# A change to a kernel

A Trainium2 kernel in raw Bass. Each change is traced through the code before it is run; then its result is given, and at the end why.

## The inputs

The reference program's inputs, by name, type and shape:

~~~text
x: float32 [2048, 512]
adj: float32 [2048, 2048]
L0_gnn_W_seq: float32 [512, 512]
L0_gnn_a1: float32 [32]
L0_gnn_a2: float32 [32]
L0_gnn_W_out: float32 [512, 512]
L0_gnn_b_out: float32 [512]
L0_ffn_gate: float32 [8, 512]
L0_ffn_corr_bias: float32 [8]
L0_ffn_w1: float32 [8, 256, 256]
L0_ffn_w2: float32 [8, 256, 256]
L0_ffn_fc1_w: float32 [256, 512]
L0_ffn_fc2_w: float32 [512, 256]
L0_ffn_up_w: float32 [2048, 512]
L0_ffn_down_w: float32 [512, 2048]
~~~

## The kernel

This version passes the check below. Parts that the changes do not touch are left out, as marked.

~~~python
from contextlib import ExitStack
import concourse.bass as bass
from concourse import mybir
f32 = mybir.dt.float32
f16 = mybir.dt.float16
f8 = mybir.dt.float8e4
f32r = mybir.dt.float32r
u8 = mybir.dt.uint8
u32 = mybir.dt.uint32
ALU = mybir.AluOpType
ACT = mybir.ActivationFunctionType
AX = mybir.AxisListType
P = 128
N = 2048
D = 512
H = 16
DH = D // H
T = N // P
# ... lines 19 to 22 left out
IC = 1024
IT = IC // P
NIC = N // IC
# ... lines 26 to 29 left out
E, LAT, INTER, SH = 8, 256, 256, 2048
TC = 512
NC_ = N // TC
TT = TC // P
KL, KI, FS = LAT // P, INTER // P, SH // P
EPS = 1e-5
ALPHA = 0.2
STEEP = 2.0 ** 60
ONE8, NEG8 = 56, 184
VTOP = 2.0 ** 14
def build(nc, x, adjT, w_seq, a1, a2, w_out, b_out, gateT, corr, w1T, w2T, fc1T, fc2T, upT, downT,
          ident_in, lower_in, out):
    s1_dram = nc.dram_tensor("s1_rows", (H, N), f32, kind="Internal").ap()
    x1_dram = nc.dram_tensor("x1_rows", (N, D), f32, kind="Internal").ap()
    w_dram = nc.dram_tensor("expert_weight_rows", (E, N), f32, kind="Internal").ap()
    ctx = ExitStack()
    with ctx:
        def sem(name):
            return ctx.enter_context(nc.semaphore(name))
        bank = [ctx.enter_context(nc.psum_tensor(f"bank{i}", [P, 512], f32)) for i in range(8)]
        SB0 = -(-nc.sbuf_base // 32) * 32
        def place(name, off, shape, dt=f32):
            return nc.alloc_sbuf_tensor_at(name, [P] + shape, dt, offset=SB0 + 4 * off)[:]
        WORDS = (nc.sbuf_usable_end - SB0) // 4
        O_ARENA = T * H * W1
        hid_t = place("hid", 0, [O_ARENA])
        arena = place("arena", O_ARENA, [WORDS - O_ARENA])
        def at(off, words, dt=f32):
            v = arena[:, off - O_ARENA:off - O_ARENA + words]
            return v if dt == f32 else v.bitcast(dt)
        O_ADJ, O_V, O_M, O_VS, O_VT, O_S1B, O_SUM = O_ARENA, 16640, 24832, 41216, 43328, 44384, 46432
        O_SMALL = O_SUM + 4 * IT * WD
        adj8 = at(O_ADJ, 8192, f8).rearrange("p (j i) -> p j i", j=T)
        adjw = at(O_ADJ, 8192, u32).rearrange("p (j i) -> p j i", j=T)
        x_sb = at(O_M, 8192).rearrange("p (t d) -> p t d", t=T)
        xnT = at(O_M + 8192, 8192).rearrange("p (k n) -> p k n", k=KD)
        m8 = at(O_M, 16384, f8).rearrange("p (b j i) -> p b j i", b=MB, j=T)
        mu8 = at(O_M, 16384, u8).rearrange("p (b j i) -> p b j i", b=MB, j=T)
        mw = at(O_M, 16384, u32).rearrange("p (b j i) -> p b j i", b=MB, j=T)
        adj_in = hid_t[:, 0:AB * N].rearrange("p (b i) -> p b i", b=AB)
        wseq_sb = hid_t[:, AB * N:AB * N + KD * D].rearrange("p (k n) -> p k n", k=KD)
# ... lines 71 to 76 stand in the diff
        sums = at(O_SUM, 2 * IT * WD).rearrange("p (b t c) -> p b t c", b=2, t=IT)
        scaled = at(O_SUM + 2 * IT * WD, 2 * IT * WD).rearrange("p (b t c) -> p b t c", b=2, t=IT)
        sT = at(O_SUM, N)[0:2 * H, :]
        top = [O_SMALL]
        def small(words, dt=f32):
            top[0] += words
# ... lines 83 to 89 stand in the diff
        bval = small(T * H).rearrange("p (t h) -> p t h", t=T)
        nval = small(T * H).rearrange("p (t h) -> p t h", t=T)
        zval = small(T * H).rearrange("p (t h) -> p t h", t=T)
        zneg = small(T * H).rearrange("p (t h) -> p t h", t=T)
        neg_s2 = small(H * T).rearrange("p (h t) -> p h t", h=H)
        step_bias = small(H * T).rearrange("p (h t) -> p h t", h=H)
        bias_now = small(2 * T).rearrange("p (b t) -> p b t", b=2)
        coef = small(H * T * 2).rearrange("p (h t c) -> p h t c", h=H, t=T)
        wa = small(KD * 2 * H).rearrange("p (k s) -> p k s", k=KD)
        a_sb = small(2 * DH).rearrange("p (s d) -> p s d", s=2)
        stat6 = small(T * 6).rearrange("p (t c) -> p t c", t=T)
        mv = small(T * 2).rearrange("p (t c) -> p t c", t=T)
        std = small(T)
        rstd = small(T)
        vmx = small(T)
        tops = small(H + 1)
        topr = small(H + 1)
        gfac = small(4)
        x_loaded = [sem(f"x_loaded{g}") for g in range(4)]
        adj_loaded = [sem(f"adj_loaded{g}") for g in range(AB)]
        consts_loaded, wseq_loaded = sem("consts_loaded"), sem("wseq_loaded")
        dve_step, act_step = sem("dve_step"), sem("act_step")
        wa_ready, var_ready, std_ready, xn_ready = sem("wa_ready"), sem("var_ready"), sem("std_ready"), sem("xn_ready")
        xt_in_psum, xt_copied, seq_in_psum, v_copied = sem("xt_in_psum"), sem("xt_copied"), sem("seq_in_psum"), sem("v_copied")
        s_in_psum = sem("s_in_psum")
# ... lines 115 to 121 stand in the diff
        DEG_BANK = [bank[0], bank[1], bank[7], bank[6]]
        def setup_loads(sp):
            for g in range(4):
                sp.dma_start(x_sb[:, 4 * g:4 * g + 4, :],
                             x[512 * g:512 * g + 512, :].rearrange("(t p) d -> p t d", p=P)
                             ).then_inc(x_loaded[g], 16)
            for g in range(4):
                sp.wait_ge(x_loaded[g], 16)
            for n in range(T):
                if n >= AB:
                    sp.wait_ge(adj_cast, n - AB + 1)
                sp.dma_start(adj_in[:, n % AB, :], adjT[n * P:(n + 1) * P, :]).then_inc(adj_loaded[n % AB], 16)
        def setup_act(act):
            act.dma_start(ident, ident_in[:, :]).then_inc(consts_loaded, 16)
            act.dma_start(a_sb[:, 0, :], a1[None, :].to_broadcast([P, DH])).then_inc(consts_loaded, 16)
            act.dma_start(a_sb[:, 1, :], a2[None, :].to_broadcast([P, DH])).then_inc(consts_loaded, 16)
            act.dma_start(wseq_sb, w_seq.rearrange("(k p) n -> p k n", p=P)).then_inc(wseq_loaded, 16)
            def copy_xt(g):
                for t in range(4 * g, 4 * g + 4):
                    act.wait_ge(xt_in_psum, t + 1)
                    nc.scalar.copy(xnT[:, :, t * P:(t + 1) * P],
                                   bank[t % 2][:, :].rearrange("p (k n) -> p k n", k=KD)).then_inc(xt_copied, 1)
            def copy_v(*tiles):
                for t in tiles:
                    act.wait_ge(seq_in_psum, t + 1)
                    nc.scalar.copy(v_sb[:, t, :], SEQ_BANK[t % 4][:, :]).then_inc(v_copied, 1)
            def root(g):
                act.wait_ge(var_ready, g + 1)
                nc.scalar.activation(std[:, 4 * g:4 * g + 4], std[:, 4 * g:4 * g + 4], ACT.Sqrt).then_inc(std_ready, 1)
            root(0)
            for g in range(4):
                copy_xt(g)
                if g == 0:
                    root(1)
                copy_v(g)
                if g < 2:
                    root(g + 2)
            for c in range(4):
                act.wait_ge(st_in_psum, c + 1)
                nc.scalar.copy(sT[:, c * 512:(c + 1) * 512], bank[4 + 3 * (c % 2)][0:2 * H, :]).then_inc(st_copied, 1)
            act.wait_ge(st_copied, 4)
            act.dma_start(s1_dram[:, :], sT[0:H, :]).then_inc(s1_stored, 16)
            act.wait_ge(expin_ready, 1)
            nc.scalar.activation(coef.rearrange("p h t c -> p t h c")[:, :, :, 0], zval, ACT.Exp)
            nc.scalar.activation(coef.rearrange("p h t c -> p t h c")[:, :, :, 1], zneg, ACT.Exp)
            nc.scalar.activation(bval, nval, ACT.Exp).then_inc(act_step, 1)
            act.wait_ge(act_step, 1)
            nc.scalar.activation(nval, nval, ACT.Exp, scale=ALPHA).then_inc(exp_ready, 1)
            act.wait_ge(s1_stored, 16)
            for k in range(2):
# ... lines 172 to 178 stand in the diff
                last = nc.gpsimd.tensor_tensor(wa_tmp[:, k].rearrange("p k h d -> p (k h) d"), wseq_sb.rearrange("p k (h d) -> p (k h) d", d=DH),
                                        a_sb[:, k:k + 1, :].to_broadcast([P, KD * H, DH]), ALU.mult)
            last.then_inc(wa_step, 1)
            half = DH // 2
            steps = 1
            rows = wa_tmp.rearrange("p s k h d -> p (s k h) d")
            while half > 1:
                pool.wait_ge(wa_step, steps)
                nc.gpsimd.tensor_tensor(rows[:, :, 0:half], rows[:, :, 0:half], rows[:, :, half:2 * half],
                                        ALU.add).then_inc(wa_step, 1)
                steps += 1
                half //= 2
            pool.wait_ge(wa_step, steps)
# ... lines 192 to 200 stand in the diff
                steps[0] += 1
                ins.then_inc(dve_step, 1)
                dve.wait_ge(dve_step, steps[0])
            def layer_norm(g):
                dve.wait_ge(x_loaded[g], 16)
                tiles = range(4 * g, 4 * g + 4)
                for t in tiles:
                    last = nc.vector.bn_stats(stat6[:, t, :], x_sb[:, t, :])
                step(last)
                for t in tiles:
                    last = nc.vector.bn_aggr(mv[:, t, :], stat6[:, t, :])
                step(last)
                nc.vector.tensor_scalar(std[:, 4 * g:4 * g + 4], mv[:, 4 * g:4 * g + 4, 1], EPS, None,
                                        ALU.add).then_inc(var_ready, 1)
                dve.wait_ge(std_ready, g + 1)
                step(nc.vector.reciprocal(rstd[:, 4 * g:4 * g + 4], std[:, 4 * g:4 * g + 4]))
                for t in tiles:
                    nc.vector.tensor_scalar(x_sb[:, t, :], x_sb[:, t, :], mv[:, t, 0:1], rstd[:, t:t + 1],
                                            ALU.subtract, ALU.mult).then_inc(xn_ready, 1)
            def cast_adjacency(*tiles):
                for t in tiles:
                    dve.wait_ge(adj_loaded[t % AB], 16 * (t // AB + 1))
                    nc.vector.tensor_scalar(adj8[:, t, :], adj_in[:, t % AB, :], -1.0, None, ALU.mult,
                                            saturate=False).then_inc(adj_cast, 1)
            def largest_v(*tiles):
                for t in tiles:
                    dve.wait_ge(v_copied, t + 1)
                    last = nc.vector.reduce_max(vmx[:, t:t + 1], v_sb[:, t, :], AX.X, apply_absolute_value=True)
                return last
            for g in range(4):
                layer_norm(g)
            cast_adjacency(0, 1, 2, 3, 4, 5)
            dve.wait_ge(s_in_psum, 1)
            nc.vector.tensor_copy(s_nat, bank[0][:, :].rearrange("p (t s) -> p t s", t=T)).then_inc(s_copied, 1)
            dve.wait_ge(s_copied, 1)
            nc.vector.reduce_max(tops[:, 0:H], s_nat[:, :, H:].rearrange("p t h -> p h t"), AX.X).then_inc(tops_ready, 1)
            nc.vector.tensor_scalar(neg_s2, s_nat[:, :, H:].rearrange("p t h -> p h t"), -1.0, None, ALU.mult)
            nc.vector.tensor_scalar(step_bias, s_nat[:, :, H:].rearrange("p t h -> p h t"), STEEP, None, ALU.mult)
            dve.wait_ge(topr_ready, 1)
            topb = topr[:, None, 0:H].to_broadcast([P, T, H])
            step(nc.vector.tensor_tensor(zval, s_nat[:, :, 0:H], topb, ALU.add))
# ... lines 242 to 246 left out
            def scale_columns():
                step(largest_v(14, 15))
                nc.vector.reduce_max(tops[:, H:H + 1], vmx, AX.X).then_inc(tops_ready, 1)
                dve.wait_ge(topr_ready, 2)
                step(nc.vector.tensor_scalar(gfac[:, 0:1], topr[:, H:H + 1], 1.0, None, ALU.max))
# ... lines 252 to 255 left out
                step(nc.vector.tensor_scalar(bval, bval, gfac[:, 2:3], None, ALU.mult))
                nc.vector.tensor_scalar(nval, nval, gfac[:, 3:4], None, ALU.mult).then_inc(bn_ready, 1)
            def apply_empty_rows(chunks):
                for c in chunks:
                    words = slice(c * P, (c + 1) * P)
                    dve.wait_ge(deg_in_psum, c + 1)
                    step(nc.vector.tensor_scalar(flag8[:, c * 512:(c + 1) * 512], DEG_BANK[c][:, :], 0.0, float(NEG8),
                                                 ALU.is_equal, ALU.mult))
                    step(nc.vector.tensor_tensor(adjw[:, :, words], adjw[:, :, words],
                                                 flagw[:, None, words].to_broadcast([P, T, P]), ALU.bitwise_or))
            return cast_adjacency, largest_v, scale_columns, apply_empty_rows
        def setup_pe(pe):
            def transpose(g):
                for t in range(4 * g, 4 * g + 4):
                    pe.wait_ge(xn_ready, t + 1)
                    if t >= 2:
                        pe.wait_ge(xt_copied, t - 1)
                    for k in range(KD):
                        last = nc.tensor.transpose(bank[t % 2][:, k * P:(k + 1) * P], x_sb[:, t, k * P:(k + 1) * P], ident)
                    last.then_inc(xt_in_psum, 1)
            def project(*tiles):
                for t in tiles:
                    pe.wait_ge(xt_copied, t + 1)
                    if t >= 4:
                        pe.wait_ge(v_copied, t - 3)
                    for k in range(KD):
                        last = nc.tensor.matmul(SEQ_BANK[t % 4][:, :], xnT[:, k, t * P:(t + 1) * P], wseq_sb[:, k, :],
                                                start=(k == 0), stop=(k == KD - 1))
                    last.then_inc(seq_in_psum, 1)
            def scores(c):
                pe.wait_ge(xt_copied, 4 * c + 4)
                if c >= 2:
                    pe.wait_ge(st_copied, c - 1)
                for k in range(KD):
                    last = nc.tensor.matmul(bank[4 + 3 * (c % 2)][0:2 * H, :], wa[:, k, :], xnT[:, k, c * 512:(c + 1) * 512],
                                            start=(k == 0), stop=(k == KD - 1))
# ... lines 292 to 301 stand in the diff
            project(0)
            transpose(1)
            project(1)
            transpose(2)
            project(2)
            transpose(3)
            project(3)
            pe.wait_ge(wa_ready, 1)
            for c in range(4):
                scores(c)
            pe.wait_ge(xt_copied, T)
            project(4)
            pe.wait_ge(st_copied, 4)
            for t in range(T):
                last = nc.tensor.transpose(bank[0][:, t * 2 * H:(t + 1) * 2 * H], sT[:, t * P:(t + 1) * P],
                                           ident[0:2 * H, 0:2 * H])
            last.then_inc(s_in_psum, 1)
# ... lines 319 to 325 stand in the diff
            pe.wait_ge(v_copied, T)
            degrees(3)
        x1 = hid_t.rearrange("p (t c) -> p t c", t=T)[:, :, 0:D]
        up_sb = place("up_sb", 8448, [KD, SH])
        down_sb = place("down_sb", 16640, [FS, D])
        xhl = [place("xt_high", 41216, [KD, N], f32r), place("xt_low", 33024, [KD, N], f32r)]
        wo_sb = place("wo_sb", 24832, [KD, D])
        xr = place("xr", 26880, [2, D])
        ident2 = place("ident2", 27904, [P])
        bout_sb = place("bout_sb", 28032, [D])
        corr_sb = place("corr_sb", 28544, [E])
        gate_sb = place("gate_sb", 28552, [KD, E])
        lower_sb = place("lower_sb", 28584, [E, E])
        hn = place("hn", 28928, [2, D])
        hT = place("hT", 24832, [2, 2, KD, P], f32r)
        wo_parts = place("wo_parts", 20736, [2, KD, D], f32r)
        bout_parts = place("bout_parts", 29952, [2, D], f32r)
        ones_r = place("ones_r", 28656, [P], f32r)
        pos = place("pos", 30976, [2, D])
        neg = place("neg", 32000, [2, D])
        top[0] = 49408
        def small_at(name, shape, dt=f32):
            words = 1
            for s in shape:
                words *= s
            top[0] += -(-words // 8) * 8
            assert top[0] <= WORDS
            return place(name, top[0] - -(-words // 8) * 8, shape, dt)
        xn2 = small_at("xn2", [2, D])
        gate_hl = small_at("gate_hl", [2, KD, E], f32r)
        rden = small_at("rden", [T, H])
        stat62 = small_at("stat62", [2, 6])
        mv2 = small_at("mv2", [T, 2])
        std2, rstd2 = small_at("std2", [T]), small_at("rstd2", [T])
        minus_half = small_at("minus_half", [1])
        enx = small_at("enx", [T, E])
        RT = 8
        score, sfc, chosen = (small_at(n, [RT, E]) for n in ("score", "sfc", "chosen"))
        gtop, gkeep = (small_at(n, [RT, 2]) for n in ("gtop", "gkeep"))
        gmax, gmin = (small_at(n, [RT, 2, 2]) for n in ("gmax", "gmin"))
# ... lines 366 to 370 left out
        WT_BANK = [bank[6], bank[6], bank[7], bank[6]]
        EARLY = 12
        LAGX, LAGG = 3, 5
        c2_loaded, wo_loaded, up_loaded, down_loaded = (sem(n) for n in ("c2_loaded", "wo_loaded", "up_loaded", "down_loaded"))
        xr_loaded = [sem("xr_loaded0"), sem("xr_loaded1")]
        half_ready = sem("half_ready")
        wo_high, wo_low, ht_low, x1_stored_late = sem("wo_high"), sem("wo_low"), sem("ht_low"), sem("x1_stored_late")
        rden_ready, hn_ready, ht_in_psum, ht_copied, y_in_psum, pos_ready, neg_step, e_ready = (sem(n) for n in (
            "rden_ready", "hn_ready", "ht_in_psum", "ht_copied", "y_in_psum", "pos_ready", "neg_step", "e_ready"))
        x1_ready, var2_ready, std2_ready, xn2_ready, xt2_in_psum, xth_copied, xtl_ready, gate_ready = (sem(n) for n in (
            "x1_ready", "var2_ready", "std2_ready", "xn2_ready", "xt2_in_psum", "xth_copied", "xtl_ready", "gate_ready"))
        gate_in_psum, enx_ready, w_ready, wt_in_psum, wt_copied, w_stored, d2, x1_stored = (sem(n) for n in (
# ... lines 383 to 385 left out
        prod_ready, hi_copied, lo_ready, vtmp_free = sem("prod_ready"), sem("hi_copied"), sem("lo_ready"), sem("vtmp_free")
        dve_compared, act_compared, own_masked = sem("dve_compared"), sem("act_compared"), sem("own_masked")
        m_ready, unit_in_psum, sums_ready, sums_free = sem("m_ready"), sem("unit_in_psum"), sem("sums_ready"), sem("sums_free")
        act_passed, pe_passed = sem("act_passed"), sem("pe_passed")
        bias_copied, scaled_step = sem("bias_copied"), sem("scaled_step")
        GROUPS = [(0, 3), (3, 3), (6, 2)]
        GROUP_OF = [(g, i - GROUPS[g][0]) for i in range(IT) for g in [min(i // 3, 2)]]
        with nc.Block() as block:
            @block.sync
            def _(sp):
                setup_loads(sp)
                def stage_s1(p, k):
                    sp.dma_start(s1b[:, k % 2, :],
                                 s1_dram[bass.ds(2 * p + k // 2, 1), (k % 2) * IC:(k % 2 + 1) * IC].to_broadcast([P, IC])
# ... lines 400 to 461 left out
            def _(dve):
# ... lines 463 to 469 left out
                def mask_own(p, k):
                    cols = slice((k % 2) * IC // 4, (k % 2 + 1) * IC // 4)
                    dve.wait_ge(dve_compared, 4 * p + k + 1)
                    nc.vector.tensor_tensor(mw[:, k, 0:DVE_J, :], mw[:, k, 0:DVE_J, :], adjw[:, 0:DVE_J, cols],
                                            ALU.bitwise_and).then_inc(own_masked, 1)
                def mask_acts(p, k):
                    cols = slice((k % 2) * IC // 4, (k % 2 + 1) * IC // 4)
                    dve.wait_ge(act_compared, 4 * p + k + 1)
                    dve.wait_ge(own_masked, 4 * p + k + 1)
                    nc.vector.tensor_tensor(mw[:, k, DVE_J:, :], mw[:, k, DVE_J:, :], adjw[:, DVE_J:, cols],
                                            ALU.bitwise_and).then_inc(m_ready, 1)
                def collect(p, k):
                    dve.wait_ge(sums_free, 4 * p + k + 1)
                    for g, (t0, n) in enumerate(GROUPS):
                        last = nc.vector.reduce_sum(
                            sums[:, k % 2, t0:t0 + n, :],
                            bank[3 * (k % 2) + g][:, 0:n * WV].rearrange("p (t s c) -> p t c s", t=n, s=2), AX.X)
                    last.then_inc(sums_ready, 1)
                def split_low():
# ... lines 489 to 492 left out
                    nc.vector.tensor_scalar(ones_r[0:1, :], ident2[0:1, :], 0.0, 1.0, ALU.mult, ALU.add).then_inc(wo_low, 1)
# ... lines 494 to 537 left out
            @block.gpsimd
            def _(pool):
                setup_pool(pool)
                def build(p, b):
                    h = 2 * p + b
                    pool.wait_ge(vtmp_free, 2 * p + b + 1)
                    vh = v_sb.rearrange("p t (h d) -> p t h d", h=H)[:, :, h, :]
                    for c, val in enumerate((bval, nval)):
                        nc.gpsimd.tensor_tensor(vtmp[:, :, c * W1:c * W1 + DH], vh,
                                                val[:, :, bass.ds(h, 1)].to_broadcast([P, T, DH]), ALU.mult)
                        last = nc.gpsimd.tensor_copy(vtmp[:, :, c * W1 + DH:(c + 1) * W1], val[:, :, bass.ds(h, 1)])
                    last.then_inc(prod_ready, 1)
                    pool.wait_ge(prod_ready, 2 * p + b + 1)
                    pool.wait_ge(hi_copied, 2 * p + b + 1)
                    nc.gpsimd.tensor_tensor(vs[:, b, :, WD:], vtmp, vs[:, b, :, 0:WD], ALU.subtract).then_inc(lo_ready, 1)
                    pool.wait_ge(lo_ready, 2 * p + b + 1)
                    pool.sem_inc(vtmp_free, 1)
                def combine(p, k):
                    h = 2 * p + k // 2
                    tiles = slice((k % 2) * IT, (k % 2 + 1) * IT)
                    pool.wait_ge(sums_ready, 4 * p + k + 3)
                    for c in range(2):
                        last = nc.gpsimd.tensor_tensor(
                            scaled[:, k % 2, :, c * W1:(c + 1) * W1], sums[:, k % 2, :, c * W1:(c + 1) * W1],
                            coef[:, h, tiles, c:c + 1].to_broadcast([P, IT, W1]), ALU.mult)
                    last.then_inc(scaled_step, 1)
                    pool.wait_ge(scaled_step, 4 * p + k + 1)
                    nc.gpsimd.tensor_tensor(hid[:, tiles, h, :], scaled[:, k % 2, :, 0:W1],
                                            scaled[:, k % 2, :, W1:], ALU.add).then_inc(sums_free, 1)
                def body(p, last):
                    for k in range(4):
                        if k % 2 and not last:
                            pool.wait_ge(unit_in_psum, 4 * p + k + 1)
                            build(p + 1, k // 2)
                        combine(p, k)
                pool.sem_inc(sums_free, 2)
                pool.sem_inc(vtmp_free, 1)
                pool.wait_ge(bn_ready, 1)
                build(0, 0)
                build(0, 1)
                with pool.Fori(0, PAIRS - 1) as p:
                    body(p, False)
                body(PAIRS - 1, True)
            @block.tensor
            def _(pe):
                setup_pe(pe)
                with pe.Fori(0, PAIRS) as p:
                    for k in range(4):
                        b = k // 2
                        if k % 2 == 0:
                            pe.wait_ge(lo_ready, 2 * p + b + 1)
                        pe.wait_ge(sums_ready, 4 * p + k + 1)
                        pe.wait_ge(m_ready, 4 * p + k + 1)
                        pe.sem_inc(pe_passed, 1)
                        for i in range(IT):
                            g, slot = GROUP_OF[i]
                            o = bank[3 * (k % 2) + g][:, slot * WV:(slot + 1) * WV]
                            od = o.rearrange("p (s c) -> p s c", s=2)[:, :, W1:WD]
                            for j in range(T):
                                last = nc.tensor.matmul(o, m8[:, k, j, i * P:(i + 1) * P], vs[:, b, j, :],
                                                        start=(j == 0), stop=(j == T - 1))
                                for ja in range(T if j == 0 else 0):
                                    nc.tensor.matmul(
                                        od, adj8[:, ja, (k % 2) * IC + i * P:(k % 2) * IC + (i + 1) * P],
                                        vs[:, b, ja, :].rearrange("p (s c) -> p s c", s=2)[:, :, W1:WD],
                                        start=False, stop=False, skip_group_check=True)
                        last.then_inc(unit_in_psum, 1)
        def project_sync(sp):
            def store(t):
                sp.wait_ge(x1_ready, t + 1)
                sp.dma_start(x1_dram[t * P:(t + 1) * P, :], x1[:, t, :]).then_inc(
                    x1_stored if t < EARLY else x1_stored_late, 16)
            for t in range(2, T):
                store(t - 2)
                sp.dma_start(xr[:, t % 2, :], x[t * P:(t + 1) * P, :]).then_inc(xr_loaded[t % 2], 16)
            sp.wait_ge(x1_stored, 16 * EARLY)
# ... lines 614 to 622 left out
        def project_act(act, prepare, unit):
            act.dma_start(up_sb, upT.rearrange("(k p) f -> p k f", p=P)).then_inc(up_loaded, 16)
            half = FS // 2
            act.dma_start(down_sb[:, 0:half, :], downT[0:half * P, :].rearrange("(f p) n -> p f n", p=P)).then_inc(down_loaded, 16)
            def copy_h(t):
# ... lines 628 to 630 left out
                nc.scalar.copy(hT[:, t % 2, 0, :, :],
                               bank[t % 2][:, :].rearrange("p (k n) -> p k n", k=KD)).then_inc(ht_copied, 1)
            def elu_parts(t):
# ... lines 634 to 636 left out
                nc.scalar.activation(neg[:, t % 2, :], bank[2 + t % 2][:, :], ACT.Relu, scale=-1.0).then_inc(neg_step, 1)
                nc.scalar.activation(pos[:, t % 2, :], bank[2 + t % 2][:, :], ACT.Relu).then_inc(pos_ready, 1)
                act.wait_ge(neg_step, t + 1)
                nc.scalar.activation(neg[:, t % 2, :], neg[:, t % 2, :], ACT.Exp, scale=-1.0).then_inc(e_ready, 1)
            def high_of_xt(t):
                act.wait_ge(xt2_in_psum, t + 1)
                nc.scalar.copy(xhl[0][:, :, t * P:(t + 1) * P],
                               bank[4 + t % 2][:, :].rearrange("p (k n) -> p k n", k=KD)).then_inc(xth_copied, 1)
            def exp_gate(g):
                act.wait_ge(gate_in_psum, RT * (g + 1))
                nc.scalar.activation(enx[:, RT * g:RT * g + RT, :],
                                     bank[6 + g][:, 0:RT * E].rearrange("p (t e) -> p t e", t=RT),
# ... lines 649 to 694 left out
        def project_dve(dve, prepare, unit):
# ... lines 696 to 700 left out
            def low_of_h(t):
                dve.wait_ge(ht_copied, t + 1)
                nc.vector.tensor_tensor(hT[:, t % 2, 1, :, :], bank[t % 2][:, :].rearrange("p (k n) -> p k n", k=KD),
# ... lines 704 to 709 left out
            def residual(t):
# ... lines 711 to 713 left out
                step(nc.vector.scalar_tensor_tensor(out=x1[:, t, :], in0=xr[:, t % 2, :], scalar=-1.0,
                                                    in1=pos[:, t % 2, :], op0=ALU.add, op1=ALU.add))
                dve.wait_ge(e_ready, t + 1)
                nc.vector.tensor_tensor(x1[:, t, :], x1[:, t, :], neg[:, t % 2, :], ALU.add).then_inc(x1_ready, 1)
# ... lines 718 to 726 left out
            def low_of_xt(t):
                dve.wait_ge(xth_copied, t + 1)
                cols = slice(t * P, (t + 1) * P)
                nc.vector.tensor_tensor(xhl[1][:, :, cols], bank[4 + t % 2][:, :].rearrange("p (k n) -> p k n", k=KD),
                                        xhl[0][:, :, cols].bitcast(f32), ALU.subtract).then_inc(xtl_ready, 1)
            def route_scores(g):
# ... lines 733 to 735 left out
                step(nc.vector.tensor_scalar(now, now, 1.0, None, ALU.add))
                step(nc.vector.reciprocal(score, now))
                step(tt(sfc, score, corr_sb[:, None, :].to_broadcast([P, RT, E]), ALU.add))
# ... lines 739 to 741 left out
                tt(gtop, gmax[:, :, :, 0], gmax[:, :, :, 1], ALU.add)
                step(tt(gmin, gmin, gmax, ALU.add))
# ... lines 744 to 748 left out
            def route_choice(g):
# ... lines 750 to 755 left out
                step(tt(pairs, pairs, larger, ALU.add))
                step(nc.vector.reduce_sum(chosen, pairs, AX.X))
            def route_weights(g):
# ... lines 759 to 762 left out
                step(nc.vector.tensor_scalar(wsum[:, 0, :], wsum[:, 0, :], 1e-20, None, ALU.add))
# ... lines 764 to 767 left out
            def spread(t):
                nc.vector.tensor_scalar(std2[:, t:t + 1], mv2[:, t, 1:2], EPS, None, ALU.add).then_inc(var2_ready, 1)
# ... lines 770 to 801 left out
        def project_pe(pe, up):
            def transpose_h(t):
# ... lines 804 to 806 left out
                for k in range(KD):
                    last = nc.tensor.transpose(bank[t % 2][:, k * P:(k + 1) * P], hn[:, t % 2, k * P:(k + 1) * P], ident2)
                last.then_inc(ht_in_psum, 1)
            def project(t):
# ... lines 811 to 813 left out
                for a in range(2):
                    nc.tensor.matmul(bank[2 + t % 2][:, :], ones_r[0:1, :], bout_parts[0:1, a, :], start=(a == 0), stop=False)
                terms = [(k, a, b) for k in range(KD) for a, b in ((0, 0), (0, 1), (1, 0))]
                for n, (k, a, b) in enumerate(terms):
                    last = nc.tensor.matmul(bank[2 + t % 2][:, :], hT[:, t % 2, a, k, :], wo_parts[:, b, k, :],
                                            start=False, stop=(n == len(terms) - 1))
                last.then_inc(y_in_psum, 1)
            def transpose_x(t):
# ... lines 822 to 824 left out
                for k in range(KD):
                    last = nc.tensor.transpose(bank[4 + t % 2][:, k * P:(k + 1) * P], xn2[:, t % 2, k * P:(k + 1) * P], ident2)
                last.then_inc(xt2_in_psum, 1)
            def gate(t):
                pe.wait_ge(xtl_ready, t + 1)
                terms = [(k, a, b) for k in range(KD) for a, b in ((0, 0), (0, 1), (1, 0))]
                for n, (k, a, b) in enumerate(terms):
                    last = nc.tensor.matmul(bank[6 + t // RT][:, t % RT * E:(t % RT + 1) * E], xhl[a][:, k, t * P:(t + 1) * P],
# ... lines 833 to 870 left out
        GEN = KL + FS + E * KI
        EXP0 = KL + FS
        NS = GEN - KL
# ... lines 874 to 884 left out
        acc = place("acc", 50432, [TT, D])
        rw = place("relu_weighted", 52480, [TC])
        assert 52480 + TC <= WORDS
        cb, ob = bank[2:4], bank[4:8]
        def up_bank(n):
            if n < KL:
                return bank[n]
            if n < EXP0:
                return bank[n % 4]
            return (bank[0], bank[1], bank[4], bank[5])[(n - EXP0) % 4]
        fc1_loaded, fc2_loaded, lat_ready, sp_passed = sem("fc1_loaded"), sem("fc2_loaded"), sem("lat_ready"), sem("sp_passed")
        ew_loaded = [sem(f"ew_loaded{i}") for i in range(EB)]
        wrow_loaded = [sem("wrow_loaded0"), sem("wrow_loaded1")]
        ea_ready, eb_ready = sem("expert_a_ready"), sem("expert_b_ready")
        a_high, a_ready, b_high, b_ready, up_in_psum, relu_ready, sq_ready, w_scaled, h_high, h_ready, down_done = (
            sem(n) for n in ("a_high", "a_ready", "b_high", "b_ready", "up_in_psum", "relu_ready", "sq_ready", "w_scaled",
                             "h_high", "h_ready", "down_done"))
        expert_used, comb_ready, y2_in_psum, acc_done = (sem(n) for n in ("expert_used", "comb_ready", "y2_in_psum", "acc_done"))
        x1_loaded = [sem(f"x1_loaded{t}") for t in range(TT)]
        stored = [sem(f"stored{t}") for t in range(TT)]
        def a_source(n):
            if n < KL:
                return fc1_sb[:, :, n * P:(n + 1) * P]
            if n < EXP0:
                return up_sb[:, :, (n - KL) * P:(n - KL + 1) * P]
            e, q = divmod(n - EXP0, KI)
            return ew[:, e % EB, 0, :].rearrange("p (k i) -> p k i", k=KL)[:, :, q * P:(q + 1) * P]
        def b_source(n):
            if n < EXP0:
                return down_sb[:, n - KL, :]
            e, q = divmod(n - EXP0, KI)
            return ew[:, e % EB, 1, q * LAT:(q + 1) * LAT]
        def expert_loaded(eng, c, n):
            if n >= EXP0 and (n - EXP0) % KI == 0:
                e = (n - EXP0) // KI
                eng.wait_ge(ew_loaded[e % EB], 32 * (E // EB) * c + 32 * (e // EB + 1))
        with nc.Block() as block:
            @block.sync
            def _(sp):
                project_sync(sp)
                sp.dma_start(fc2_sb, fc2T.rearrange("(k p) n -> p k n", p=P)).then_inc(fc2_loaded, 16)
                with sp.Fori(0, NC_) as c:
                    for t in range(TT):
                        sp.wait_ge(stored[t], 16 * c + 16)
                        sp.sem_inc(sp_passed, 1)
                        sp.dma_start(acc[:, t, :], x1_dram[bass.ds(c * TC + t * P, P), :]).then_inc(x1_loaded[t], 16)
                    for e in range(E):
# ... lines 932 to 938 left out
                        sp.dma_start(wrow[:, e % 2, :],
                                     w_dram[e:e + 1, bass.ds(c * TC, TC)].to_broadcast([P, TC])
                                     ).then_inc(wrow_loaded[e % 2], 16)
                    for t in range(TT):
                        sp.wait_ge(acc_done, 2 * TT * c + 3 * TT + t + 1)
                        sp.sem_inc(sp_passed, 1)
                        sp.dma_start(out[bass.ds(c * TC + t * P, P), :], acc[:, t, :]).then_inc(stored[t], 16)
                for t in range(TT):
                    sp.wait_ge(stored[t], 16 * (NC_ + 1))
            @block.scalar
            def _(act):
# ... lines 950 to 960 left out
                def high_h(c, n):
                    act.wait_ge(sq_ready, NS * c + n - KL + 1)
                    act.wait_ge(down_done, NS * c + n - KL + 1)
                    nc.scalar.copy(hhl[:, n % 2, 0, :], relu_sb[:, n % 2, :]).then_inc(h_high, 1)
                def unit(c, n, last=False):
# ... lines 966 to 968 left out
                    else:
                        act.wait_ge(h_ready, NS * c + n - KL + 1)
# ... lines 971 to 977 left out
                    if n >= KL:
                        m = n - KL
                        act.wait_ge(down_done, NS * c + m + 1)
                        src = b_source(n)
                        nc.scalar.copy(sb_[:, n % 2, 0, 0:src.shape[1]], src).then_inc(b_high, 1)
                def body(c, last):
# ... lines 984 to 986 left out
                    act.wait_ge(down_done, NS * c + NS + 2)
# ... lines 988 to 1001 left out
            def _(dve):
                dve.sem_inc(h_ready, 2)
                dve.sem_inc(expert_used, EB)
                dve.sem_inc(acc_done, 2 * TT)
                def low_a(n, count):
                    if n >= EXP0:
                        return
                    dve.wait_ge(a_high, count)
# ... lines 1010 to 1015 left out
                    low_a(1, 2)
                def low_h(c, n):
                    m = n - KL
                    dve.wait_ge(h_high, NS * c + m + 1)
                    nc.vector.tensor_tensor(hhl[:, n % 2, 1, :], relu_sb[:, n % 2, :], hhl[:, n % 2, 0, :].bitcast(f32),
                                            ALU.subtract).then_inc(h_ready, 1)
                    if n >= EXP0 and (n - EXP0) % KI == KI - 1:
                        dve.wait_ge(h_ready, NS * c + m + 3)
                        dve.wait_ge(eb_ready, E * KI * c + n - EXP0 + 1)
                        dve.sem_inc(expert_used, 1)
                def unit(c, n, last=False):
                    m = n - KL
                    r = relu_sb[:, n % 2, :]
                    dve.wait_ge(relu_ready, GEN * c + n + 1)
                    if n < KL:
                        nc.vector.tensor_tensor(lhl[:, 1, n, :], up_bank(n)[:, :], lhl[:, 0, n, :].bitcast(f32),
                                                ALU.subtract).then_inc(lat_ready, 1)
                    elif n < EXP0:
                        nc.vector.tensor_tensor(r, r, r, ALU.mult).then_inc(sq_ready, 1)
                        if n > KL:
                            low_h(c, n - 1)
                    else:
                        e, q = divmod(n - EXP0, KI)
                        if q == 0:
                            dve.wait_ge(wrow_loaded[e % 2], 16 * (E // 2) * c + 16 * (e // 2 + 1))
                        dve.wait_ge(sq_ready, NS * c + m)
                        nc.vector.tensor_tensor(rw, r, wrow[:, e % 2, :], ALU.mult).then_inc(w_scaled, 1)
                        low_h(c, n - 1)
                        dve.wait_ge(w_scaled, E * KI * c + n - EXP0 + 1)
                        nc.vector.tensor_tensor(r, r, rw, ALU.mult).then_inc(sq_ready, 1)
                    if n + 2 < GEN:
                        low_a(n + 2, GEN * c + n + 3)
                    elif not last:
                        low_a(n + 2 - GEN, GEN * c + n + 3)
                    if n >= KL:
                        if n < EXP0:
# ... lines 1052 to 1062 stand in the diff
                    low_h(c, GEN - 1)
                    if not last:
                        for n in range(KL):
                            unit(c + 1, n)
                    for t in range(TT):
                        dve.wait_ge(y2_in_psum, TT * c + t + 1)
                        dve.wait_ge(acc_done, 2 * TT * c + 2 * TT + t + 1)
                        nc.vector.tensor_tensor(acc[:, t, :], ob[t][:, :], acc[:, t, :], ALU.add).then_inc(acc_done, 1)
                project_dve(dve, prepare, unit)
                dve.wait_ge(x1_stored_late, 16 * (T - EARLY))
                with dve.Fori(0, NC_ - 1) as c:
                    body(c, False)
                body(NC_ - 1, True)
            @block.gpsimd
            def _(pool):
                project_pool(pool)
                for t in range(TT):
                    pool.sem_inc(stored[t], 16)
                with pool.Fori(0, NC_) as c:
                    for n in range(EXP0 - 2, GEN):
                        if n + 2 < GEN:
                            pool.wait_ge(a_high, GEN * c + n + 3)
                            src = a_source(n + 2)
                            nc.gpsimd.tensor_tensor(sa[:, n % 2, 1, 0:KL, :], src, sa[:, n % 2, 0, 0:KL, :].bitcast(f32),
                                                    ALU.subtract).then_inc(ea_ready, 1)
                        if n >= EXP0:
                            pool.wait_ge(b_high, NS * c + n - KL + 1)
                            nc.gpsimd.tensor_tensor(sb_[:, n % 2, 1, 0:LAT], b_source(n), sb_[:, n % 2, 0, 0:LAT].bitcast(f32),
                                                    ALU.subtract).then_inc(eb_ready, 1)
            @block.tensor
            def _(pe):
                TERMS = ((0, 0), (0, 1), (1, 0))
                pe.sem_inc(down_done, 2)
                def up(c, n, first=False):
                    if n in (EXP0, EXP0 + 1):
                        pe.wait_ge(relu_ready, GEN * c + n - 1)
                    elif n in (EXP0 + 2, EXP0 + 3):
                        pe.wait_ge(acc_done, 2 * TT * c + 2 * TT + n - EXP0 - 1)
# ... lines 1101 to 1104 left out
                    if n == EXP0:
                        pe.wait_ge(lat_ready, KL * c + KL)
                    if n < EXP0:
                        pe.wait_ge(a_ready, EXP0 * c + n + 1)
                    else:
                        pe.wait_ge(ea_ready, E * KI * c + n - EXP0 + 1)
                    kk = KD if n < EXP0 else KL
                    mm = [(k, a, b) for k in range(kk) for a, b in TERMS]
                    for i, (k, a, b) in enumerate(mm):
                        if n >= EXP0:
# ... lines 1115 to 1117 left out
                        else:
                            rhs = xhl[b][:, k, bass.ds(c * TC, TC)]
# ... lines 1120 to 1122 left out
                def down(c, n):
                    m = n - KL
                    if m == 0:
                        pe.wait_ge(acc_done, 2 * TT * c + 2 * TT)
                    pe.wait_ge(h_ready, NS * c + m + 3)
                    if n < EXP0:
                        pe.wait_ge(b_ready, FS * c + m + 1)
                    else:
                        pe.wait_ge(eb_ready, E * KI * c + n - EXP0 + 1)
                    if n < EXP0:
                        for t in range(TT):
                            for a, b in TERMS:
                                last = nc.tensor.matmul(ob[t][:, :], hhl[:, n % 2, a, t * P:(t + 1) * P], sb_[:, n % 2, b, :],
                                                        start=(m == 0 and (a, b) == TERMS[0]),
                                                        stop=(n == EXP0 - 1 and (a, b) == TERMS[-1]))
                    else:
                        for l in range(KL):
                            for a, b in TERMS:
                                last = nc.tensor.matmul(cb[l][:, :], sb_[:, n % 2, a, l * P:(l + 1) * P], hhl[:, n % 2, b, :],
                                                        start=(n == EXP0 and (a, b) == TERMS[0]),
                                                        stop=(n == GEN - 1 and (a, b) == TERMS[-1]))
                    last.then_inc(down_done, 1)
                def body(c, last):
# ... lines 1146 to 1153 left out
                    for t in range(TT):
                        for l in range(KL):
                            mm = nc.tensor.matmul(ob[t][:, :], comb_sb[:, l, t * P:(t + 1) * P], fc2_sb[:, l, :],
# ... lines 1157 to 1168 left out
def kernel(**inputs):
# ... lines 1170 to 1173 left out
    data = {
# ... lines 1175 to 1190 left out
        "lower": np.tril(np.ones((E, E), np.float32), -1).reshape(-1),
# ... lines 1192 to 1198 left out
    args.append(nc.dram_tensor("out_0", (N, D), f32, kind="ExternalOutput").ap())
# ... lines 1200 to 1202 left out
~~~

## The check

Each version is built for the chip and then run in the instruction-level simulator with its race detector on. The run must end, and the outputs must be finite and agree with the reference within bounds. A version can fail by a data race, a semaphore race, a deadlock, NaN or inf, wrong values, a read of memory that it has not written, or a refusal by the build. The simulator fills memory that was never written with NaN and refuses most reads of bytes that still belong to an earlier tile.

## Change 1, to the kernel above

~~~diff
--- before.py
+++ after.py
@@ -71,6 +71,7 @@
         hid = hid_t.rearrange("p (t h c) -> p t h c", t=T, h=H)
         v_sb = at(O_V, T * D).rearrange("p (t d) -> p t d", t=T)
         vs = at(O_VS, 2112, f16).rearrange("p (b j c) -> p b j c", b=2, j=T)
+        count = at(O_VS, N)
         wa_tmp = at(O_VS, 2 * KD * D).rearrange("p (s k h d) -> p s k h d", s=2, k=KD, h=H)
         vtmp = at(O_VT, 1056).rearrange("p (j c) -> p j c", j=T)
         s1b = at(O_S1B, 2048).rearrange("p (b i) -> p b i", b=NIC)
@@ -83,7 +84,7 @@
             assert top[0] <= WORDS
             return at(top[0] - words, words, dt)
         ident = small(P)
-        ones16 = small(P // 2, f16)
+        ones = small(P)
         flag8 = small(N // 4, u8)
         flagw = flag8.bitcast(u32)
         s_nat = small(T * 2 * H).rearrange("p (t s) -> p t s", t=T)
@@ -115,7 +116,7 @@
         s_copied, st_in_psum, st_copied, s1_stored = sem("s_copied"), sem("st_in_psum"), sem("st_copied"), sem("s1_stored")
         tops_ready, topr_ready, expin_ready, exp_ready = sem("tops_ready"), sem("topr_ready"), sem("expin_ready"), sem("exp_ready")
         s1_staged = [sem("s1_staged_lo"), sem("s1_staged_hi")]
-        bn_ready = sem("bn_ready")
+        bn_ready, counted = sem("bn_ready"), sem("counted")
         ones_ready, deg_in_psum = sem("ones_ready"), sem("deg_in_psum")
         adj_cast, wa_step = sem("adj_cast"), sem("wa_step")
         SEQ_BANK = [bank[2], bank[3], bank[5], bank[6]]
@@ -172,7 +173,11 @@
                 act.dma_start(s1b[:, k, :], s1_dram[0:1, k * IC:(k + 1) * IC].to_broadcast([P, IC])).then_inc(s1_staged[k], 16)
             return copy_v
         def setup_pool(pool):
-            nc.gpsimd.memset(ones16, 1.0).then_inc(ones_ready, 1)
+            nc.gpsimd.memset(ones, 1.0).then_inc(ones_ready, 1)
+            def largest(n):
+                cols = (slice(0, H), slice(H, H + 1))[n]
+                pool.wait_ge(tops_ready, n + 1)
+                nc.gpsimd.partition_all_reduce(topr[:, cols], tops[:, cols], P, bass.bass_isa.ReduceOp.max).then_inc(topr_ready, 1)
             pool.wait_ge(wseq_loaded, 16)
             pool.wait_ge(consts_loaded, 48)
             for k in range(2):
@@ -192,9 +197,15 @@
             for k in range(2):
                 last = nc.gpsimd.tensor_tensor(wa[:, :, k * H:(k + 1) * H], wa_tmp[:, k, :, :, 0], wa_tmp[:, k, :, :, 1], ALU.add)
             last.then_inc(wa_ready, 1)
-            for n, cols in enumerate((slice(0, H), slice(H, H + 1))):
-                pool.wait_ge(tops_ready, n + 1)
-                nc.gpsimd.partition_all_reduce(topr[:, cols], tops[:, cols], P, bass.bass_isa.ReduceOp.max).then_inc(topr_ready, 1)
+            pool.wait_ge(wa_ready, 1)
+            for t in range(1, T):
+                pool.wait_ge(adj_cast, t + 1)
+                if t > 1:
+                    pool.wait_ge(counted, t - 1)
+                nc.gpsimd.tensor_tensor(count, adj8[:, 0, :] if t == 1 else count, adj8[:, t, :], ALU.add).then_inc(counted, 1)
+                if t == 10:
+                    largest(0)
+            largest(1)
         def setup_dve(dve):
             steps = [0]
             def step(ins):
@@ -292,10 +303,8 @@
                 last.then_inc(st_in_psum, 1)
             def degrees(*chunks):
                 for c in chunks:
-                    for j in range(T):
-                        last = nc.tensor.matmul(DEG_BANK[c][:, :], ones16, adj8[:, j, c * 512:(c + 1) * 512],
-                                                start=(j == 0), stop=(j == T - 1))
-                    last.then_inc(deg_in_psum, 1)
+                    nc.tensor.matmul(DEG_BANK[c][:, :], ones, count[:, c * 512:(c + 1) * 512],
+                                     start=True, stop=True).then_inc(deg_in_psum, 1)
             pe.wait_ge(consts_loaded, 48)
             transpose(0)
             pe.wait_ge(wseq_loaded, 16)
@@ -319,7 +328,7 @@
             project(5, 6, 7, 8, 9, 10, 11, 12, 13)
             pe.wait_ge(s_copied, 1)
             pe.wait_ge(ones_ready, 1)
-            pe.wait_ge(adj_cast, T)
+            pe.wait_ge(counted, T - 1)
             degrees(0, 1)
             project(14, 15)
             degrees(2)
@@ -1052,11 +1061,12 @@
                             dve.wait_ge(b_high, NS * c + m + 1)
                             nc.vector.tensor_tensor(sb_[:, n % 2, 1, :], b_source(n), sb_[:, n % 2, 0, :].bitcast(f32),
                                                     ALU.subtract).then_inc(b_ready, 1)
-                    if n == EXP0:
-                        dve.wait_ge(down_done, NS * c + FS + 2)
-                        for t in range(TT):
-                            dve.wait_ge(x1_loaded[t], 16 * c + 16)
-                            nc.vector.tensor_tensor(acc[:, t, :], ob[t][:, :], acc[:, t, :], ALU.add).then_inc(acc_done, 1)
+                    if EXP0 <= n < EXP0 + TT:
+                        t = n - EXP0
+                        if t == 0:
+                            dve.wait_ge(down_done, NS * c + FS + 2)
+                        dve.wait_ge(x1_loaded[t], 16 * c + 16)
+                        nc.vector.tensor_tensor(acc[:, t, :], ob[t][:, :], acc[:, t, :], ALU.add).then_inc(acc_done, 1)
                 def body(c, last):
                     for n in range(KL, GEN):
                         unit(c, n, last)
~~~

### Trace

1. The hunks in order.
- Views: `count = at(O_VS, N)`, 2048 f32 words at 41216, over `vs` and `wa_tmp`.
- Small area: `ones16` (64 words) becomes `ones` (128 words, f32).
- Semaphores: `counted` is added.
- `setup_pool`, start: memsets `ones` and defines `largest(n)`.
- `setup_pool`, end: waits `wa_ready`, sums the 16 `adj8` tiles into `count` in 15 adds, calls `largest(0)` after the add at t = 10 and `largest(1)` at the end.
- `degrees`: one f32 matmul per chunk from `ones` and `count`, instead of 16 matmuls on `adj8`.
- PE: `adj_cast >= T` becomes `counted >= T - 1`.
- Late DVE `unit`: the four `acc` adds, formerly all at n = EXP0, go to n = EXP0..EXP0+3, one each.

2. Space. D/P gives KD = 4; the matching widths give W1 = 33, WD = 66, so O_SMALL = 46432 + 4·8·66 = 48544. The small pieces are ident 128, ones 128, flag8 512, s_nat 512, four values 1024, neg_s2 and step_bias 512, bias_now 32, coef 512, wa 128, a_sb 64, stat6 96, mv 32, std/rstd/vmx 48, tops/topr 34, gfac 4. The sum is 3766 words, or 15064 bytes. The end is word 52310, byte 209240. The passing assertion `52480 + TC <= WORDS` guarantees 52992 words, 211968 bytes. It fits.

3. Is `count` safe against `wa_tmp`? `wa_tmp` covers 41216 to 45312; `count` covers 41216 to 43264. The last readers of `wa_tmp` are the Pool adds into `wa`, and `last.then_inc(wa_ready, 1)` is on the second of them. The Trainium skill (GPSIMD page) says that consecutive Pool instructions are no barrier between the cores, but that each core does its own partitions' share of one instruction before starting the next. Both `wa` adds are elementwise on the same partitions, and `pool.wait_ge(wa_ready, 1)` is the added fence before `count` is written. This closes.

4. Are the new operands legal? The Pool adds read SBUF fp8 and f32 and write SBUF f32, with no PSUM operand. The matmul has a [128,128] stationary and a [128,512] moving f32 operand, and its output is 512 f32 values, exactly one bank. Its `ones` are ordered by `pe.wait_ge(ones_ready, 1)`. The counts are small negative integers, at most 2048 in magnitude after the partition sum, so the test against 0.0 keeps its meaning.

5. The adds by hand. At t = 1 Pool waits `adj_cast >= 2` and reads tiles 0 and 1. At t = 2 it waits `adj_cast >= 3` and `counted >= 1`. At t = 10 it waits `adj_cast >= 11` and `counted >= 9`, adds, then runs `largest(0)`. At t = 15 it waits `adj_cast >= 16` and `counted >= 14`. The final `counted` is 15, which equals the PE wait `T - 1`. The in-place chain is ordered by `counted`.

6. Question: can `adj_cast` reach 11 before `largest(0)` is needed? Its only printed increment is in DVE's `cast_adjacency`. The DVE order is four `layer_norm(g)`, then `cast_adjacency(0, 1, 2, 3, 4, 5)`, leaving `adj_cast` = 6. DVE then waits `s_in_psum`, copies `s_nat`, computes `tops` with `.then_inc(tops_ready, 1)`, issues two scalings and reaches `dve.wait_ge(topr_ready, 1)`. No omission stands between these lines. Casts 6 and later come after this wait in DVE's queue.

7. The other side. `topr_ready` is raised only in `largest`. Pool issues `largest(0)` only under `if t == 10`, behind the waits of t = 6 to 10. With `adj_cast` = 6, the add at t = 5 passes (`adj_cast >= 6`). At t = 6 Pool stands at `pool.wait_ge(adj_cast, 7)`. DVE stands at `topr_ready >= 1`. Each needs the other.

8. Could some other engine break it? SP only waits on `adj_cast` in `setup_loads`. ACT, whose setup is printed to the s1 stage, copies `sT`, stores it, and stops at `act.wait_ge(expin_ready, 1)`; `expin_ready` depends on `zval`, which DVE forms only after `topr_ready`, so the omitted ACT code beyond it is not reached. That dependency rests partly on the omitted lines 242 to 246, but ACT's printed lines before it do not increment `adj_cast` in any case. PE runs to `pe.wait_ge(counted, T - 1)`, that is 15, while `counted` stays at 5. Before the change, Pool waited only for `tops_ready >= 1` before its first reduction, and that is met. The cycle is new and independent of timing.

9. Does anything stop the run before that point? `s_in_psum` needs the transposes and `project(4)`. `st_copied >= 4` needs `wa_ready`, which Pool raises before the new loop. So DVE really reaches its wait.

10. Is `count` safe against `vs`? ACT's high part of `vs` follows `prod_ready`, which follows `bn_ready`. `degrees(2)` and `degrees(3)` read `count`, the latter after `v_copied >= T`. Whether `bn_ready` comes after `deg_in_psum >= 4` depends on how DVE's main block orders `scale_columns` and `apply_empty_rows`. Those lines are left out, so this stays a possible race, and it lies after the blocked point. `vtmp` starts at 43328, clear of `count`.

11. The late `acc` adds. EXP0 = 18, so t = n − 18 takes 0 to 3, with E·KI = 16 expert units, so all four occur. Increments per pass stay at TT. PE's `up` for EXP0+2 needs `acc_done` one higher, given in DVE unit EXP0; EXP0+3 needs two, given in unit EXP0+1. Unit EXP0+1 needs only `relu_ready` and `h_high` of earlier work. The `down_done` wait at t = 0 covers all four `ob` banks, since no expert `down` writes them. No fault appears in the printed lines.

12. Weighing: the `vs`/`count` overlap is only possible and later. The cycle in steps 6 and 7 occurs on every schedule: DVE waits for `topr_ready` with six casts done, and Pool wants the seventh before it can reach `largest(0)`. The forecast is a deadlock in setup.

Verdict before the run: it deadlocks (chance of passing: 3 in 100).

### Result

The version deadlocked.

~~~text
DeadlockException: Deadlock detected!
simulate(): machine quiescent with 35 timeline(s) still parked — deadlock:
  core 0 I-117: parked on SemWait { wait: SyncWait { sync_type: semaphore, id: 134, ant_name: Some("adj_cast"), wait_mode: sem_ge_imm, wait_value: Some(7), wait_reg: None }, receive_overhead_ns: 0 }
  core 0 I-1410: parked on SemWait { wait: SyncWait { sync_type: semaphore, id: 118, ant_name: Some("v_copied"), wait_mode: sem_ge_imm, wait_value: Some(5), wait_reg: None }, receive_overhead_ns: 29 }
  core 0 I-263: parked on SemWait { wait: SyncWait { sync_type: semaphore, id: 126, ant_name: Some("expin_ready"), wait_mode: sem_ge_imm, wait_value: Some(1), wait_reg: None }, receive_overhead_ns: 8 }
[cut]
~~~

## Trying a fix

Steps 6 and 7 found it: I-117 is Pool at `adj_cast` 7, and I-263 at `expin_ready` follows. `largest(0)` must follow the add at t = 5, the last that six casts feed. For step 10's possible overlap, Pool also waits `deg_in_psum` 4 before `build`.

~~~diff
--- before.py
+++ after.py
@@ -204,5 +204,5 @@
                     pool.wait_ge(counted, t - 1)
                 nc.gpsimd.tensor_tensor(count, adj8[:, 0, :] if t == 1 else count, adj8[:, t, :], ALU.add).then_inc(counted, 1)
-                if t == 10:
+                if t == 5:
                     largest(0)
             largest(1)
@@ -583,4 +583,5 @@
                 pool.sem_inc(vtmp_free, 1)
                 pool.wait_ge(bn_ready, 1)
+                pool.wait_ge(deg_in_psum, 4)
                 build(0, 0)
                 build(0, 1)
~~~

placeholder Chance of passing: 80 in 100.

The patched version passed the check.

The run confirms that `if t == 5:` cures the cycle; it was not run on a chip. "must follow the add at t = 5" is too strong: a call before the loop would also do. "I-117 is Pool" is unproven, since SP's `n - AB + 1` also reaches 7. The `deg_in_psum` wait, untested alone, guards a guess at left-out lines and may give up overlap of `build` with `degrees`. The forecast gives a number and no reason.

## Why change 1 failed

The rule comes from the code: two engines deadlock when each stands at a wait whose missing increment lies behind the other's wait. DVE stands at `topr_ready` 1 with six casts done, and Pool stands at `adj_cast` 7 before it can reach `largest(0)`. Before the change, Pool waited only for `tops_ready` before reducing, so DVE's later casts did not matter to it. The Trainium skill's page on debugging hangs lists unsatisfiable semaphore waits as a cause of kernel hangs, so a chip would hang too (not run).

The trace in hindsight. Steps 6 and 7 decided it and hold. Step 8 is false where it says "PE runs to `pe.wait_ge(counted, T - 1)`": `project` at t = 8 first waits `v_copied` for 5, and the printed ACT copies before `expin_ready` give 4. Step 8 also leaned on left-out lines for what raises `expin_ready`; the message shows that wait parked. Step 11's "needs only" leaves out `sq_ready`, `w_scaled` and `x1_loaded[1]`, which does no harm here. The 52310 words of step 2 recount correctly. Step 10's overlap of `count` and `vs` was left open on left-out lines; no run shows it, and the patched version orders it with `pool.wait_ge(deg_in_psum, 4)`.

To carry over. When a step that another engine waits for is moved behind new waits, such as those of a counting loop, count how many increments that engine gives before it waits for the step, and compare with the highest count that must be reached before the step.
